# GpSimd second pass: staging of the per-tile affine coefficients moved two tiles ahead of the tile being normalised

A Trainium2 kernel in raw Bass, reviewed for correctness before it was run.

## The reference

~~~python
import numpy as np
import jax
import jax.numpy as jnp
def _softmax(x, axis=-1):
    return jax.nn.softmax(x, axis=axis)
def _gelu(x):
    return jax.nn.gelu(x, approximate=True)
def _silu(x):
    return jax.nn.silu(x)
def _sigmoid(x):
    return jax.nn.sigmoid(x)
def _layernorm(x, axis=-1, eps=1e-5):
    m = jnp.mean(x, axis=axis, keepdims=True)
    v = jnp.var(x, axis=axis, keepdims=True)
    return (x - m) / jnp.sqrt(v + eps)
def _scatter_add(tgt, idx, src, axis=0):
    return tgt.at[idx].add(src)
def _segment_sum(src, seg, n):
    return jax.ops.segment_sum(src, seg, n)
kernel_name = 'mk_conv_preact_d1_conv_nchw32_8ffce0'
def setup_inputs(seed: int = 0):
    np.random.seed(seed)
    _w = jnp.asarray
    def _rec_inputs():
        import jax
        import jax.numpy as jnp
        _gk = jax.random.key(seed)
        x = 7.572e-06 + 1 * jax.random.normal(jax.random.fold_in(_gk, 1), (4, 32, 384, 196), jnp.float32)
        return x
    x = _rec_inputs()
    def _L0_conv_setup():
        import jax, jax.numpy as jnp
        import numpy as np
        from jax import lax
        T, B, C, H, N = (4, 32, 384, 1536, 196)
        TAU = 1.5
        V_TH = 1.0
        EPS = 1e-05
        ALPHA = 2.0
        @jax.custom_vjp
        def spike_fn(v):
            return (v >= 0.0).astype(v.dtype)
        def _spike_fwd(v):
            return (spike_fn(v), v)
        def _spike_bwd(v, g):
            pi_half_alpha = np.pi / 2.0 * ALPHA
            grad = ALPHA / 2.0 / (1.0 + (pi_half_alpha * v) ** 2)
            return (g * grad,)
        spike_fn.defvjp(_spike_fwd, _spike_bwd)
        def lif(x_seq):
            def step(v, x):
                v = v + (x - v) / TAU
                s = spike_fn(v - V_TH)
                s_d = lax.stop_gradient(s)
                v = v * (1.0 - s_d)
                return (v, s)
            _, s_seq = lax.scan(step, jnp.zeros_like(x_seq[0]), x_seq)
            return s_seq
        def batchnorm(x, gamma, beta):
            mean = jnp.mean(x, axis=(0, 1, 3), keepdims=True)
            var = jnp.var(x, axis=(0, 1, 3), keepdims=True)
            g = gamma[None, None, :, None]
            b = beta[None, None, :, None]
            return g * (x - mean) * lax.rsqrt(var + EPS) + b
        key = jax.random.key(seed)
        ks = jax.random.split(key, 4)
        return {'x': jax.random.normal(ks[0], (T, B, C, N), jnp.float32), 'fc1_w': jax.random.normal(ks[1], (H, C), jnp.float32) / np.float32(np.sqrt(C)), 'fc1_b': jnp.zeros((H,), jnp.float32), 'fc1_gamma': jnp.ones((H,), jnp.float32), 'fc1_beta': jnp.zeros((H,), jnp.float32), 'fc2_w': jax.random.normal(ks[2], (C, H), jnp.float32) / np.float32(np.sqrt(H)), 'fc2_b': jnp.zeros((C,), jnp.float32), 'fc2_gamma': jnp.ones((C,), jnp.float32), 'fc2_beta': jnp.zeros((C,), jnp.float32)}
    _L0_conv_all = _L0_conv_setup()
    _L0_conv_in = {k: v for k, v in _L0_conv_all.items() if k in ('fc1_w', 'fc1_b', 'fc1_gamma', 'fc1_beta', 'fc2_w', 'fc2_b', 'fc2_gamma', 'fc2_beta', )}
    del _L0_conv_all
    return {
        "x": x,
        "L0_conv_fc1_w": _L0_conv_in["fc1_w"],
        "L0_conv_fc1_b": _L0_conv_in["fc1_b"],
        "L0_conv_fc1_gamma": _L0_conv_in["fc1_gamma"],
        "L0_conv_fc1_beta": _L0_conv_in["fc1_beta"],
        "L0_conv_fc2_w": _L0_conv_in["fc2_w"],
        "L0_conv_fc2_b": _L0_conv_in["fc2_b"],
        "L0_conv_fc2_gamma": _L0_conv_in["fc2_gamma"],
        "L0_conv_fc2_beta": _L0_conv_in["fc2_beta"],
    }
def reference(x, L0_conv_fc1_w, L0_conv_fc1_b, L0_conv_fc1_gamma, L0_conv_fc1_beta, L0_conv_fc2_w, L0_conv_fc2_b, L0_conv_fc2_gamma, L0_conv_fc2_beta):
    import jax
    import jax.numpy as jnp
    def _L0_conv_ref(x, fc1_w, fc1_b, fc1_gamma, fc1_beta, fc2_w, fc2_b, fc2_gamma, fc2_beta):
        import jax, jax.numpy as jnp
        import numpy as np
        from jax import lax
        T, B, C, H, N = (4, 32, 384, 1536, 196)
        TAU = 1.5
        V_TH = 1.0
        EPS = 1e-05
        ALPHA = 2.0
        @jax.custom_vjp
        def spike_fn(v):
            return (v >= 0.0).astype(v.dtype)
        def _spike_fwd(v):
            return (spike_fn(v), v)
        def _spike_bwd(v, g):
            pi_half_alpha = np.pi / 2.0 * ALPHA
            grad = ALPHA / 2.0 / (1.0 + (pi_half_alpha * v) ** 2)
            return (g * grad,)
        spike_fn.defvjp(_spike_fwd, _spike_bwd)
        def lif(x_seq):
            def step(v, x):
                v = v + (x - v) / TAU
                s = spike_fn(v - V_TH)
                s_d = lax.stop_gradient(s)
                v = v * (1.0 - s_d)
                return (v, s)
            _, s_seq = lax.scan(step, jnp.zeros_like(x_seq[0]), x_seq)
            return s_seq
        def batchnorm(x, gamma, beta):
            mean = jnp.mean(x, axis=(0, 1, 3), keepdims=True)
            var = jnp.var(x, axis=(0, 1, 3), keepdims=True)
            g = gamma[None, None, :, None]
            b = beta[None, None, :, None]
            return g * (x - mean) * lax.rsqrt(var + EPS) + b
        h = batchnorm(x, fc2_gamma, fc2_beta)
        h = lif(h)
        h = jnp.einsum('tbcn,hc->tbhn', h, fc1_w) + fc1_b[None, None, :, None]
        h = batchnorm(h, fc1_gamma, fc1_beta)
        h = lif(h)
        out = jnp.einsum('tbhn,ch->tbcn', h, fc2_w) + fc2_b[None, None, :, None]
        return out
    def _gn(v, G=16, eps=1e-5):
        B_, C_, H_, W_ = v.shape
        g = v.reshape(B_, G, C_ // G, H_, W_)
        m = jnp.mean(g, axis=(2, 3, 4), keepdims=True)
        s = jnp.var(g, axis=(2, 3, 4), keepdims=True)
        return ((g - m) / jnp.sqrt(s + eps)).reshape(v.shape)
    def _ln_c(v, eps=1e-6):
        m = jnp.mean(v, axis=1, keepdims=True)
        s = jnp.var(v, axis=1, keepdims=True)
        return (v - m) / jnp.sqrt(s + eps)
    def _ln_t(v, eps=1e-5):
        m = jnp.mean(v, axis=-1, keepdims=True)
        s = jnp.var(v, axis=-1, keepdims=True)
        return (v - m) / jnp.sqrt(s + eps)
    def _to_tokens(v):
        B_, C_, H_, W_ = v.shape
        return v.reshape(B_, C_, H_ * W_).transpose(0, 2, 1)
    def _from_tokens(t, like):
        B_, C_, H_, W_ = like.shape
        return t.transpose(0, 2, 1).reshape(B_, C_, H_, W_)
    x = x + _L0_conv_ref(_gn(x), L0_conv_fc1_w, L0_conv_fc1_b, L0_conv_fc1_gamma, L0_conv_fc1_beta, L0_conv_fc2_w, L0_conv_fc2_b, L0_conv_fc2_gamma, L0_conv_fc2_beta)
    return x
_drawn_inputs = setup_inputs
def setup_inputs(seed=0):
    import zlib
    import numpy as np
    out = dict(_drawn_inputs(seed))
    spreads = {'L0_conv_fc1_b': (0.0, 0.1),
     'L0_conv_fc1_gamma': (1.0, 0.2),
     'L0_conv_fc1_beta': (0.0, 0.1),
     'L0_conv_fc2_b': (0.0, 0.1),
     'L0_conv_fc2_gamma': (1.0, 0.2),
     'L0_conv_fc2_beta': (0.0, 0.1)}
    factors = {}
    for name, (base, spread) in spreads.items():
        noise = np.random.default_rng([zlib.crc32(name.encode()), seed]).standard_normal(out[name].shape)
        drawn = base * np.exp(spread * noise) if base else spread * noise
        out[name] = jnp.asarray(drawn.astype(out[name].dtype))
    for name, factor in factors.items():
        out[name] = (out[name] * factor).astype(out[name].dtype)
    return out
~~~

## The kernel before

This version passed the check below.

Parts that the change does not touch are left out, as marked.

~~~python
from contextlib import ExitStack
import concourse.bass as bass
from concourse import mybir
F32 = mybir.dt.float32
F16 = mybir.dt.float16
F8 = mybir.dt.float8e4
I32 = mybir.dt.int32
U32 = mybir.dt.uint32
ALU = mybir.AluOpType
ACT = mybir.ActivationFunctionType
AX = mybir.AxisListType
T, B, C, H, N = 4, 32, 384, 1536, 196
P = 128
PAIR = 2
G = B // PAIR
PN = PAIR * N
TN = T * PN
KC = C // P
HC = H // P
TOKENS = T * B * N
TAU = 1.5
EPS = 1e-5
XRING = 4
TOK = 112
NQ = TN // TOK // 2
KEPT_AFTER = (1, 3, 5, 6)
STRING = 4
SPIKE_WORDS = KC * TN // 4
AHEAD = 2
FIRST_KEPT = 2
HP = HC // 2
G1_JOBS = HC
G2_JOBS = KC
COVSCALE = 16384.0
def spiking_mlp(nc, x, fc1_w, fc1_b, fc1_gamma, fc1_beta, fc2_w, fc2_b, fc2_gamma, fc2_beta, out):
    with ExitStack() as ctx:
        def sb(name, shape, dt):
            return ctx.enter_context(nc.sbuf_tensor(name, shape, dt))
        def sem(name):
            return ctx.enter_context(nc.semaphore(name))
# ... lines 41 to 66 left out
        NS = G * T * KC
# ... lines 68 to 74 left out
        h_kept = nc.dram_tensor("h_kept", (HC, P, TN), F32, kind="Internal").ap()
        XT = T * KC * PN
        QW = 2 * C
        ARENA = XRING * XT + KC * PN + STRING * QW // 2
# ... lines 79 to 84 left out
        CW = C + 1
# ... lines 86 to 107 left out
        psum = ctx.enter_context(nc.psum_tensor("psum", [P, 8, 512], F32))
        halves = psum[:, :, :].rearrange("p (f t) (b n) -> p f (t b) n", f=2, b=PAIR)[:, :, :, 0:N]
        gram = [psum[:, 0, 0:C], psum[:, 1, 0:C - P], psum[:, 2, 0:C - 2 * P]]
        GN_BANK, RATE_BANK, KEPT_BANK = 7, 3, 3
# ... lines 112 to 159 left out
        def wait_first(eng, name, semaphore, value):
            eng.wait_ge(semaphore, value)
            if not isinstance(value, int):
                eng.sem_inc(waited[name], 1)
        def dram(a, t, g):
# ... lines 165 to 175 left out
        def _(sp):
# ... lines 177 to 184 left out
            for r in range(XRING):
                sp.wait_ge(x_free, G + r + 1)
                load_tile(r, r)
            def second_pass_moves(g, r, kept):
                if isinstance(g, int) and g == FIRST_KEPT + HC:
                    for n in range(2):
                        sp.wait_ge(kept_stored[n], 16 * 2 * HC)
                wait_first(sp, "sp", spikes1_ready, g + 1)
                sp.dma_start(spikes1_all[:, bass.ds(g * SPIKE_WORDS, SPIKE_WORDS)],
                             spikes1[:, r % 2, :, :].rearrange("p k n -> p (k n)").bitcast(U32)
                             ).then_inc(spikes1_kept[r % 2], 16)
                if not (isinstance(g, int) and g >= G - XRING):
                    load_tile(g + XRING, r)
                elif g == G - XRING:
                    sp.dma_start(w1_again, fc1_w.rearrange("(m p) c -> p m c", p=P)).then_inc(w_loaded[0], 16)
                if kept:
                    m = g - FIRST_KEPT
                    for t in range(T):
# ... lines 203 to 231 left out
        def _(act):
# ... lines 233 to 276 left out
            def keep_out(g, t):
                m = g - FIRST_KEPT
                act.wait_ge(kept_done, m * T + (t + 1))
                if not (isinstance(m, int) and m == 0 and t < 2):
                    act.wait_ge(kept_stored[t % 2], m * 32 + 16 * (t // 2))
                act.activation(h_stage[:, t % 2, :], psum[:, KEPT_BANK, 0:PN], ACT.Copy).then_inc(kept_read, 1)
            X_ROUND = 16 * T
            first = (G // XRING) * X_ROUND
            for g in range(AHEAD):
                for t in range(T):
                    normalise(g, g, first + X_ROUND, t)
            def second_pass_act(g, r, kept):
                more = not (isinstance(g, int) and g >= G - AHEAD)
                rounds = (g - r) * (X_ROUND // XRING) + (first + X_ROUND + (X_ROUND if r + AHEAD >= XRING else 0))
                for q in range(NQ):
                    turn_out(g, r, q)
                    if kept and q in KEPT_AFTER:
                        keep_out(g, KEPT_AFTER.index(q))
                    if more and q % 2 == 0:
                        normalise(g + AHEAD, (r + AHEAD) % XRING, rounds, q // 2)
            second_pass(act, second_pass_act)
            act.wait_ge(root_in, 3)
            act.activation(tiny[:, 3, :], tiny[:, 2, :], ACT.Sqrt).then_inc(root_out, 1)
            def hidden(s, m):
                wait_first(act, "act", g1_done, s * G1_JOBS + (m + 1))
                if isinstance(s, int) and s * HP + m // 2 < 2:
                    pass
                else:
# ... lines 305 to 308 left out
            def job_half(s, m):
                if isinstance(s, int) and s == 0:
                    return m % 2
                return (m + m // 4 + parity[0]) % 2
# ... lines 313 to 340 left out
        def _(dve):
# ... lines 342 to 377 left out
                return v.rearrange("p (s k) -> p s k", k=KC)
            def over_chunks(v):
                return v.unsqueeze(2).to_broadcast([P, G * T, KC])
            def over_slots(v):
                return v.unsqueeze(1).to_broadcast([P, G * T, KC])
            def newton_rsqrt(dst, var, tmp, n):
                dve.sem_inc(root_in, 1)
                dve.wait_ge(root_out, n)
                link(dve.reciprocal(dst, dst))
                link(dve.tensor_tensor(tmp, dst, dst, ALU.mult))
                link(dve.tensor_tensor(tmp, tmp, var, ALU.mult))
                link(dve.tensor_scalar(tmp, tmp, -0.5, 1.5, ALU.mult, ALU.add))
                link(dve.tensor_tensor(dst, dst, tmp, ALU.mult))
            dve.sem_inc(gn_sums, 1)
            sums = psum[:, GN_BANK, 0:G * T]
            dve.wait_ge(gn_sums, 2)
            link(dve.tensor_scalar(gn_mean, sums, 1.0 / C, None, ALU.mult))
            link(dve.tensor_tensor(by_chunk(mu), by_chunk(mu), over_chunks(gn_mean), ALU.subtract))
            link(dve.tensor_tensor(tmp_a, mu, mu, ALU.mult))
            link(dve.tensor_tensor(tmp_a, tmp_a, m2, ALU.add))
            dve.sem_inc(gn_sums, 1)
            dve.wait_ge(gn_sums, 4)
            link(dve.tensor_scalar(gn_var, sums, 1.0 / C, EPS, ALU.mult, ALU.add))
            newton_rsqrt(gn_rstd, gn_var, gn_tmp, 1)
            link(dve.tensor_tensor(by_chunk(mu), by_chunk(mu), over_chunks(gn_rstd), ALU.mult))
            bn_mean, bn_var, bn_rstd, bn_tmp, bn_scale = (tiny[:, i, 0:KC] for i in (1, 2, 3, 4, 5))
            link(dve.tensor_reduce(bn_mean, mu.rearrange("p (s k) -> p k s", k=KC), AX.X, ALU.add))
            link(dve.tensor_scalar(bn_mean, bn_mean, 1.0 / (G * T), None, ALU.mult))
            dve.tensor_tensor(gn_tmp, gn_rstd, gn_rstd, ALU.mult).then_inc(gn_squared, 1)
            link(dve.tensor_tensor(by_chunk(tmp_a), by_chunk(mu), over_slots(bn_mean), ALU.subtract))
            dve.wait_ge(gn_squared, 1)
            link(dve.tensor_tensor(by_chunk(tmp_b), by_chunk(m2), over_chunks(gn_tmp), ALU.mult))
            link(dve.tensor_tensor(tmp_a, tmp_a, tmp_a, ALU.mult))
            link(dve.tensor_tensor(tmp_a, tmp_a, tmp_b, ALU.add))
            link(dve.tensor_reduce(bn_var, tmp_a.rearrange("p (s k) -> p k s", k=KC), AX.X, ALU.add))
            link(dve.tensor_scalar(bn_var, bn_var, 1.0 / (G * T), EPS, ALU.mult, ALU.add))
            newton_rsqrt(bn_rstd, bn_var, bn_tmp, 2)
            dve.wait_ge(par_loaded, 96)
            link(dve.tensor_tensor(bn_scale, par2[:, 1, :], bn_rstd, ALU.mult))
            link(dve.scalar_tensor_tensor(out=gn_shift, in0=gn_mean, scalar=-1.0, in1=gn_rstd,
                                          op0=ALU.mult, op1=ALU.mult))
            for k in range(KC):
                a = affine1[:, :, k:T * KC:KC]
                b = affine1[:, :, T * KC + k:2 * T * KC:KC]
                link(dve.tensor_scalar(a, gn_rstd.rearrange("p (g t) -> p g t", g=G), bn_scale[:, k:k + 1],
                                       1.0 / TAU, ALU.mult, ALU.mult))
                link(dve.tensor_scalar(b, gn_shift.rearrange("p (g t) -> p g t", g=G), bn_mean[:, k:k + 1],
                                       bn_scale[:, k:k + 1], ALU.subtract, ALU.mult))
                link(dve.tensor_scalar(b, b, par2[:, 2, k:k + 1], 1.0 / TAU, ALU.add, ALU.mult))
            dve.sem_inc(affine1_ready, 1)
            KEEP = 1.0 - 1.0 / TAU
            HALF = KC * N
            def lif1(g, r):
                flat = [[x_ring[:, r, t, b, :, :].rearrange("p k n -> p (k n)") for b in range(PAIR)] for t in range(T)]
                state = [lif1_state[:, b * HALF:(b + 1) * HALF] for b in range(PAIR)]
                per_tile = 2 * PAIR * (T - 1)
                n = 0
                for t in range(T - 1):
                    if t == 0:
                        dve.wait_ge(y_act, g * T + (1 + XRING * T))
                        dve.wait_ge(y_pool, g * T + 1)
                    for b in range(PAIR):
                        if t > 0:
                            dve.wait_ge(lif1_step, g * per_tile + (n - 1))
                        dve.scalar_tensor_tensor(out=state[b], in0=flat[t][b], scalar=1.0, in1=flat[t][b],
                                                 op0=ALU.is_lt, op1=ALU.mult).then_inc(lif1_step, 1)
                        n += 1
                    dve.wait_ge(y_act, g * T + (t + 2 + XRING * T))
                    dve.wait_ge(y_pool, g * T + (t + 2))
                    for b in range(PAIR):
                        dve.wait_ge(lif1_step, g * per_tile + (n - 1))
                        dve.scalar_tensor_tensor(out=flat[t + 1][b], in0=state[b], scalar=KEEP, in1=flat[t + 1][b],
                                                 op0=ALU.mult, op1=ALU.add).then_inc(lif1_step, 1)
                        n += 1
                dve.wait_ge(turned, (g + 1) * NQ)
                dve.wait_ge(spikes1_kept[r % 2], kept_round(g, r))
                wait_first(dve, "dve", lif1_step, g * per_tile + n)
                dve.tensor_scalar(spikes1[:, r % 2, :, :].rearrange("p k (u n) -> p u k n", n=N),
                                  x_ring[:, r, :, :, :, :].rearrange("p t b k n -> p (t b) k n"),
                                  1.0, None, ALU.is_ge, saturate=False).then_inc(spikes1_ready, 1)
            def kept_round(g, r):
                return g * 8 - 8 * (r % 2) + 16
            dve.sem_inc(g2_read, 1)
            dve.sem_inc(spikes1_kept[0], 16)
            dve.sem_inc(spikes1_kept[1], 16)
            with dve.Fori(0, G // XRING) as i:
                for r in range(XRING):
                    lif1(i * XRING + r, r)
            dve.wait_ge(gram_step, G * NQ + STRING)
            rate = tiny[:, 6, 0:KC]
            for k in range(KC):
                dve.tensor_tensor(diag[:, k, :], gram[k][:, 0:P], ident[:, :], ALU.mult).then_inc(diag_ready, 1)
            dve.wait_ge(diag_ready, KC)
            link(dve.tensor_reduce(rate, diag, AX.X, ALU.add))
            link(dve.tensor_scalar(rate, rate, 1.0 / TOKENS, None, ALU.mult))
            dve.wait_ge(rates_ready, 1)
            link(dve.tensor_scalar(rate_row, psum[:, RATE_BANK, 0:C], COVSCALE / TOKENS, None, ALU.mult))
            for k in range(KC):
                link(dve.tensor_scalar(outer[:, k * P:C], rate_row[:, k * P:C], rate[:, k:k + 1], None, ALU.mult))
                if k < KC - 1:
                    dve.tensor_scalar(cov[:, k, C:CW], rate[:, k:k + 1], COVSCALE, None, ALU.mult)
                    link(dve.scalar_tensor_tensor(out=cov[:, k, k * P:C], in0=gram[k], scalar=COVSCALE / TOKENS,
                                                  in1=outer[:, k * P:C], op0=ALU.mult, op1=ALU.subtract))
                    link(dve.tensor_scalar(cov[:, k, (k + 1) * P:C], cov[:, k, (k + 1) * P:C], 2.0, None, ALU.mult))
                else:
                    dve.tensor_scalar(cov[:, k, C:CW], rate[:, k:k + 1], COVSCALE, None, ALU.mult)
                    link(dve.scalar_tensor_tensor(out=cov[:, k, k * P:C], in0=gram[k], scalar=COVSCALE / TOKENS,
                                                  in1=outer[:, k * P:C], op0=ALU.mult, op1=ALU.subtract))
                link(dve.tensor_copy(cov_hi[:, k, k * P:CW], cov[:, k, k * P:CW]))
                dve.tensor_tensor(cov_lo[:, k, k * P:CW], cov[:, k, k * P:CW], cov_hi[:, k, k * P:CW], ALU.subtract
                                  ).then_inc(cov_ready, 1)
            h_var, h_mean = tiny[:, 7, :], tiny[:, 8, :]
            dve.wait_ge(w_loaded[0], 32)
            for m in range(HC):
                dve.wait_ge(wcov_ready, m + 1)
                bank = 4 + m % 4
                if m >= 2:
                    dve.wait_ge(wcov_read, 2 * m - 2)
                dve.tensor_copy(h_mean[:, m:m + 1], psum[:, bank, C:CW]).then_inc(wcov_read, 1)
                dve.tensor_tensor_reduce(prod[:, m % 2, :].rearrange("p (k c) -> p k c", k=KC),
                                         psum[:, bank, 0:C].rearrange("p (k c) -> p k c", k=KC),
                                         w1_again[:, m, :].rearrange("p (c k) -> p k c", k=KC), 1.0, 0.0,
                                         ALU.mult, ALU.add, h_var[:, m:m + 1]).then_inc(wcov_read, 1)
            dve.wait_ge(wcov_read, 2 * HC)
            bias, gamma, beta = par1[:, 0, :], par1[:, 1, :], par1[:, 2, :]
            inv = scale1[:, 1, :]
            t2, t3, t4 = tiny[:, 2, :], tiny[:, 3, :], tiny[:, 4, :]
            for v in (h_var, h_mean):
                link(dve.tensor_tensor(v, v, inv, ALU.mult))
                link(dve.tensor_scalar(v, v, 1.0 / COVSCALE, None, ALU.mult))
            link(dve.tensor_tensor(h_mean, h_mean, bias, ALU.add))
            link(dve.tensor_scalar(t2, h_var, EPS, None, ALU.add))
            newton_rsqrt(t3, t2, t4, 3)
            link(dve.tensor_tensor(t3, t3, gamma, ALU.mult))
            link(dve.scalar_tensor_tensor(out=affine2[:, 0, :], in0=inv, scalar=1.0 / TAU, in1=t3,
                                          op0=ALU.mult, op1=ALU.mult))
            link(dve.tensor_tensor(t4, bias, h_mean, ALU.subtract))
            link(dve.tensor_tensor(t4, t4, t3, ALU.mult))
            link(dve.tensor_tensor(t4, t4, beta, ALU.add))
            link(dve.tensor_scalar(affine2[:, 1, :], t4, 1.0 / TAU, None, ALU.mult))
            dve.sem_inc(affine2_ready, 1)
            def lif2(s, q, slot):
                base = s * HP + q
                v = [hid[:, q % 2, :, t * PN:(t + 1) * PN] for t in range(T)]
                dve.wait_ge(g1_read, s * G1_JOBS + 2 * (q + 1))
                n = 0
                for t in range(T - 1):
                    dve.scalar_tensor_tensor(out=lif2_state, in0=v[t], scalar=1.0, in1=v[t],
                                             op0=ALU.is_lt, op1=ALU.mult).then_inc(lif2_step, 1)
                    n += 1
                    dve.wait_ge(lif2_step, base * 6 + n)
                    dve.scalar_tensor_tensor(out=v[t + 1], in0=lif2_state, scalar=KEEP, in1=v[t + 1],
                                             op0=ALU.mult, op1=ALU.add).then_inc(lif2_step, 1)
                    n += 1
                    if t < T - 2:
                        dve.wait_ge(lif2_step, base * 6 + n)
                if q == 0 and not (isinstance(s, int) and s < 2):
                    dve.wait_ge(g2_done, (s - 1) * G2_JOBS + 1)
                wait_first(dve, "dve", lif2_step, base * 6 + n)
                dve.tensor_scalar(spikes2[:, slot, 2 * q:2 * q + 2, :], hid[:, q % 2, :, :], 1.0, None, ALU.is_ge,
                                  saturate=False).then_inc(spikes2_ready, 1)
            def result(n, k, half):
                dve.wait_ge(g2_done, n * G2_JOBS + (k + 2))
                dve.wait_ge(resid_biased, n * G2_JOBS + (k + 1))
                dve.scalar_tensor_tensor(out=resid[:, :, k, :], in0=halves[:, half, :, :], scalar=scale2[:, 1, k:k + 1],
                                         in1=resid[:, :, k, :], op0=ALU.mult, op1=ALU.add).then_inc(g2_read, 1)
            def step(s, slot, first_result):
                for k in range(KC):
                    lif2(s, 2 * k, slot)
                    lif2(s, 2 * k + 1, slot)
                    result(s - 1, k, (first_result + k) % 2)
            for q in range(HP):
                lif2(0, q, 0)
            with dve.Fori(0, (G - 2) // 2) as i:
                for u in range(2):
                    step(i * 2 + (u + 1), (u + 1) % 2, u)
            step(G - 1, (G - 1) % 2, 0)
            for k in range(KC):
                result(G - 1, k, (1 + k) % 2)
        @block.gpsimd
        def _(pool):
            pool.memset(ones[:, :], 1.0).then_inc(consts_set, 1)
            pool.memset(ident[:, :], 0.0).then_inc(consts_set, 1)
            pool.memset(spikes_turned[:, 0, :, :], 0.0).then_inc(zeros_set, 1)
            pool.wait_ge(consts_set, 2)
            pool.affine_select(out=ident[:, :], in_=ident[:, :], compare_op=ALU.not_equal, fill=1.0, base=0,
                               pattern=[[-1, P]], channel_multiplier=1).then_inc(consts_set, 1)
            pool.wait_ge(consts_set, 3)
            pool.tensor_copy(ident8[:, :], ident[:, :], saturate=False).then_inc(consts_set, 1)
            for q in range(9 + HC):
                pool.wait_ge(w_hi_set, 2 * (q + 1))
                if q < 9:
                    cols, at_w = 512, (slice(None), q // 3, slice((q % 3) * 512, (q % 3 + 1) * 512))
                    high, low = w1_hi[at_w], w1_lo[at_w]
                else:
                    cols, high, low = C, w2_hi[:, q - 9, :], w2_lo[:, q - 9, :]
                pool.tensor_tensor(low, w_turned[:, q % 4, 0:cols], high, ALU.subtract).then_inc(w_lo_set, 1)
            pool.wait_ge(affine1_ready, 1)
            X_ROUND = 16 * T
            first = (G // XRING) * X_ROUND
            def second_pass_pool(g, r, kept):
                wait_first(pool, "pool", y_act, (g + 1) * T)
                pool.tensor_copy(affine1_now[:, r:r + 1, :], affine1[:, bass.ds(g, 1), :]).then_inc(affine1_copied, 1)
                wait_first(pool, "pool", affine1_copied, g + 1)
                wait_first(pool, "pool", x_loaded[r], (g - r) * (X_ROUND // XRING) + (first + X_ROUND))
                for t in range(T):
                    for k in (1, 2):
                        e = t * KC + k
                        ins = pool.tensor_scalar(x_ring[:, r, t, :, k, :], x_ring[:, r, t, :, k, :],
                                                 affine1_now[:, r, e:e + 1],
                                                 affine1_now[:, r, T * KC + e:T * KC + e + 1], ALU.mult, ALU.add)
                    ins.then_inc(y_pool, 1)
                if kept:
                    m = g - FIRST_KEPT
                    if not (isinstance(m, int) and m < 2):
                        wait_first(pool, "pool", kept_done, (m - 1) * T)
                    for w, half in enumerate((w1_hi, w1_lo)):
                        pool.tensor_copy(w_stage[:, r % 2, w, :, :], half[:, :, bass.ds(m * P, P)]
                                         ).then_inc(kept_weights, 1)
            second_pass(pool, second_pass_pool)
            def bring_back(s, slot):
                pool.tensor_copy(spikes1[:, slot, :, :].rearrange("p k n -> p (k n)").bitcast(U32),
                                 spikes1_all[:, bass.ds((s + 1) * SPIKE_WORDS, SPIKE_WORDS)]
                                 ).then_inc(spikes1_back, 1)
            def add_bias(n, k):
                wait_first(pool, "pool", resid_loaded, n * (16 * T) + 16 * T)
                pool.tensor_scalar(resid[:, :, k, :], resid[:, :, k, :], 1.0, par2[:, 0, k:k + 1], ALU.mult, ALU.add
                                   ).then_inc(resid_biased, 1)
            for r in range(2):
                pool.wait_ge(spikes1_kept[r], 16 * (G // 2 + 1))
            pool.wait_ge(turned, (G + 2) * NQ)
            bring_back(0, 0)
            bring_back(1, 1)
            def step(s, slot, more):
                for k in range(KC):
                    add_bias(s - 1, k)
                if more:
                    wait_first(pool, "pool", g1_done, s * G1_JOBS)
                    bring_back(s + 1, slot)
            with pool.Fori(0, (G - 4) // 2) as i:
                for u in range(2):
                    step(i * 2 + (u + 1), u, True)
            step(G - 3, 0, True)
            for s in (G - 2, G - 1, G):
                step(s, 0, False)
        @block.tensor
        def _(pe):
            pe.wait_ge(consts_set, 4)
            for q in range(9 + HC):
                if q >= 4:
                    pe.wait_ge(w_hi_set, 2 * (q - 3))
                if q < 9:
                    pe.wait_ge(w_scaled, 4 * (q % 3 + 1))
                    for i in range(4):
                        ins = pe.transpose(psum[:, q % 4, i * P:(i + 1) * P],
                                           w1_nat[:, 4 * (q % 3) + i, q // 3:C:KC], ident[:, :])
                else:
                    pe.wait_ge(w_scaled, HC + KC)
                    m = q - 9
                    for k in range(KC):
                        ins = pe.transpose(psum[:, q % 4, k * P:(k + 1) * P], w2_nat[:, k, m * P:(m + 1) * P],
                                           ident[:, :])
                ins.then_inc(w_transposed, 1)
            for n, v in enumerate((mu, tmp_a)):
                pe.wait_ge(gn_sums, 2 * n + 1)
                for k in range(KC):
                    ins = pe.matmul(psum[:, GN_BANK, 0:G * T], ones[:, :], v.rearrange("p (s k) -> p k s", k=KC)[:, k, :],
                                    start=(k == 0), stop=(k == KC - 1))
                ins.then_inc(gn_sums, 1)
            pe.wait_ge(zeros_set, 1)
            pe.wait_ge(w_hi_set, 2 * (9 + HC))
            for k in range(KC):
                ins = pe.matmul(gram[k], spikes_turned[:, 0, 0, 0:P], spikes_turned[:, 0, 1, k * P:C], start=True, stop=True)
            ins.then_inc(gram_step, STRING)
            pe.sem_inc(turned, 2 * NQ)
            pe.sem_inc(g2_done, 1)
            def turn(g, r, q):
                place = r * NQ + q
                wait_first(pe, "pe", turned_ready, g * NQ + (q + 1))
                for i in range(2):
                    for k in range(KC):
                        o = (2 * q + i) * TOK
                        ins = pe.matmul(psum[0:TOK, 4 + 2 * (place % 2) + i, k * P:(k + 1) * P],
                                        spikes1[:, r % 2, k, o:o + TOK], ident8[:, :], start=True, stop=True)
                ins.then_inc(turned, 1)
            def add_gram(g, r, q):
                place = (r * NQ + q) % STRING
                wait_first(pe, "pe", turned_ready, g * NQ + (q + 3))
                for i in range(2):
                    for k in range(KC):
                        ins = pe.matmul(gram[k], spikes_turned[0:TOK, place, i, k * P:(k + 1) * P],
                                        spikes_turned[0:TOK, place, i, k * P:C], start=False, stop=True,
                                        skip_group_check=True)
                ins.then_inc(gram_step, 1)
            def keep_product(g, r, t):
                m = g - FIRST_KEPT
                if t == 0:
                    wait_first(pe, "pe", kept_weights, m * 2 + 2)
                if not (isinstance(m, int) and m == 0 and t == 0):
                    wait_first(pe, "pe", kept_read, m * T + t)
                n = 0
                for w in range(2):
                    for k in range(KC):
                        ins = pe.matmul(psum[:, KEPT_BANK, 0:PN], w_stage[:, r % 2, w, k, :],
                                        spikes_tile0[:, k, t * PN:(t + 1) * PN], start=(n == 0), stop=(n == 2 * KC - 1))
                        n += 1
                ins.then_inc(kept_done, 1)
            def second_pass_pe(g, r, kept):
                wait_first(pe, "pe", spikes1_ready, g + 1)
                if isinstance(g, int) and g == FIRST_KEPT:
                    pe.wait_ge(spikes1_kept[0], 32)
                for q in range(NQ):
                    turn(g, r, q)
                    if q >= 1:
                        add_gram(g, r, q - 1)
                    if kept and q in KEPT_AFTER[:-1]:
                        keep_product(g, r, KEPT_AFTER.index(q))
                add_gram(g, r, NQ - 1)
                if kept:
                    keep_product(g, r, T - 1)
            second_pass(pe, second_pass_pe)
            pe.wait_ge(diag_ready, KC)
            pe.wait_ge(kept_read, HC * T)
            pe.matmul(psum[:, RATE_BANK, 0:C], ones[:, :], diag.rearrange("p k c -> p (k c)"), start=True, stop=True
                      ).then_inc(rates_ready, 1)
            pe.wait_ge(w_lo_set, 9 + HC)
            pe.wait_ge(turned_ready, G * NQ + 2)
            for m in range(HC):
                if m >= 4:
                    pe.wait_ge(wcov_read, 2 * (m - 3))
                for k in range(KC):
                    if m == 0:
                        pe.wait_ge(cov_ready, k + 1)
                    for w in (w1_hi, w1_lo):
                        for cv in (cov_hi, cov_lo):
                            ins = pe.matmul(psum[:, 4 + m % 4, k * P:CW], w[:, k, m * P:(m + 1) * P], cv[:, k, k * P:CW],
                                            start=(k == 0 and w is w1_hi and cv is cov_hi), stop=(k == KC - 1),
                                            skip_group_check=True)
                ins.then_inc(wcov_ready, 1)
            def first_product(s, m, half, slot):
                n = 0
                for w in (w1_hi, w1_lo):
                    for k in range(KC):
                        for t in range(T):
                            ins = pe.matmul(halves[:, half, t * PAIR:(t + 1) * PAIR, :], w[:, k, m * P:(m + 1) * P],
                                            spikes1[:, slot, k, t * PN:(t + 1) * PN],
                                            start=(n == 0), stop=(n == 2 * KC - 1))
                        n += 1
                ins.then_inc(g1_done, 1)
            def second_product(k, half, slot):
                n = 0
                for w in (w2_hi, w2_lo):
                    for m in range(HC):
                        for t in range(T):
                            ins = pe.matmul(halves[:, half, t * PAIR:(t + 1) * PAIR, :], w[:, m, k * P:(k + 1) * P],
                                            spikes2[:, slot, m, t * PN:(t + 1) * PN],
                                            start=(n == 0), stop=(n == 2 * HC - 1))
                        n += 1
                ins.then_inc(g2_done, 1)
            pe.wait_ge(spikes1_back, 1)
            for m in range(HC):
                if m == 1:
                    pe.wait_ge(wcov_read, 2 * HC)
                if m >= 2:
                    pe.wait_ge(g1_read, m - 1)
                first_product(0, m, m % 2, 0)
            def step(s, slot, first_half):
                wait_first(pe, "pe", spikes1_back, s + 1)
                j = 0
                for k in range(KC):
                    for i in range(4):
                        m = 4 * k + i
                        if j == 0:
                            wait_first(pe, "pe", g1_read, s * G1_JOBS)
                        elif i == 1 and k > 0:
                            wait_first(pe, "pe", g2_read, (s - 1) * G2_JOBS + (k + 1))
                        elif i == 0:
                            wait_first(pe, "pe", g1_read, s * G1_JOBS + m)
                        elif j == 1:
                            wait_first(pe, "pe", g2_read, (s - 1) * G2_JOBS + 1)
                        else:
                            wait_first(pe, "pe", g1_read, s * G1_JOBS + (m - 1))
                        first_product(s, m, (first_half + j) % 2, slot)
                        j += 1
                    if k == 0:
                        wait_first(pe, "pe", spikes2_ready, s * HP)
                    wait_first(pe, "pe", g1_read, s * G1_JOBS + (4 * k + 3))
                    second_product(k, (first_half + j) % 2, 1 - slot)
                    j += 1
            with pe.Fori(0, (G - 2) // 2) as i:
                for u in range(2):
                    step(i * 2 + (u + 1), (u + 1) % 2, u)
            for s in (G - 1, G):
                for k in range(KC):
                    if k == 0:
                        pe.wait_ge(spikes2_ready, s * HP)
                        pe.wait_ge(g1_read, (G - 1) * G1_JOBS)
                    pe.wait_ge(g2_read, (s - 1) * G2_JOBS + k)
                    second_product(k, (s - (G - 1) + k) % 2, (s - 1) % 2)
_INS = ["x", "L0_conv_fc1_w", "L0_conv_fc1_b", "L0_conv_fc1_gamma", "L0_conv_fc1_beta",
        "L0_conv_fc2_w", "L0_conv_fc2_b", "L0_conv_fc2_gamma", "L0_conv_fc2_beta"]
def kernel(**inputs):
    import numpy as np
    import concourse.bacc as bacc
# ... lines 782 to 784 left out
    for name in _INS:
        a = np.ascontiguousarray(inputs[name])
        arrays[f"in_{name}"] = a
        args.append(nc.dram_tensor(f"in_{name}", a.shape, mybir.dt.from_np(a.dtype), kind="ExternalInput").ap())
    args.append(nc.dram_tensor("out_0", (T, B, C, N), F32, kind="ExternalOutput").ap())
# ... lines 790 to 793 left out
~~~

## The change

ScalarE normalises tiles `AHEAD` = 2 in front of the rest of the second pass, but GpSimd copied a tile's coefficients into `affine1_now` only when it reached that tile itself. The change splits the copy into `copy_affine`, issues tiles 0 and 1 up front, and then issues tile g+2 at the start of GpSimd's work on tile g. ScalarE should then find its scale and shift already staged and no longer wait for GpSimd to finish the previous tile. Slots, semaphores and wait formulas stay the same.

~~~diff
--- before.py
+++ after.py
@@ -574,11 +574,16 @@
                 pool.tensor_tensor(low, w_turned[:, q % 4, 0:cols], high, ALU.subtract).then_inc(w_lo_set, 1)
             pool.wait_ge(affine1_ready, 1)
             X_ROUND = 16 * T
             first = (G // XRING) * X_ROUND
-            def second_pass_pool(g, r, kept):
+            def copy_affine(g, r):
                 wait_first(pool, "pool", y_act, (g + 1) * T)
                 pool.tensor_copy(affine1_now[:, r:r + 1, :], affine1[:, bass.ds(g, 1), :]).then_inc(affine1_copied, 1)
+            for g in range(AHEAD):
+                copy_affine(g, g)
+            def second_pass_pool(g, r, kept):
+                if not (isinstance(g, int) and g >= G - AHEAD):
+                    copy_affine(g + AHEAD, (r + AHEAD) % XRING)
                 wait_first(pool, "pool", affine1_copied, g + 1)
                 wait_first(pool, "pool", x_loaded[r], (g - r) * (X_ROUND // XRING) + (first + X_ROUND))
                 for t in range(T):
                     for k in (1, 2):
~~~

## The check

The check is the build for the chip, then a run in the instruction-level simulator with its race detector on. The run must end, and the outputs must be finite and agree with the reference within bounds. The ways it can end:

A. it passes
B. a data race: two accesses to the same memory (SBUF, PSUM or DRAM) that nothing orders, a PSUM bank conflict among them
C. a semaphore race: a wait that different increments can meet, or an increment or clear that is not ordered with a wait and can change what the wait sees
D. deadlock or hang: instructions wait on each other for ever, whether the build finds the cycle, the simulator stops, or the run times out
E. NaN or inf turns up in an output or on the way
F. wrong values: finite, but they differ from the reference by more than the check allows
G. a read of memory that was never written or still holds another tile's data, or an access out of bounds
H. the build refuses the kernel: no space, an operand or instruction that the hardware rules do not allow, or a check of the builder such as low-precision accumulation
I. the chip stops the program with an error

## The review, before the run

G = 16, T = 4 and XRING = 4, so `affine1_now` has four slots. Each slot is written by GpSimd and read by GpSimd as pointer scalars. ScalarE's `normalise` is among the omitted lines; it is taken to read the slot as well.

**Counts.** Copies 0 and 1 come from the prologue and copies 2 to 15 from iterations 0 to 13. Iterations 14 and 15 are skipped by `g >= G - AHEAD`. That makes 16 increments of `affine1_copied` in tile order, so `affine1_copied >= g + 1` still means that copy g has landed. The read-after-write on the slot is safe.

**Indices.** `(r + AHEAD) % XRING` is the slot of tile g+2. The largest index is 15, inside `affine1`. `affine1_ready` precedes every copy. Safe.

**ScalarE against the overwrite.** DVE's `g * T + (1 + XRING * T)` shows that `y_act` has a baseline of 16. Copy g+2 waits for `y_act >= (g + 3) * T`, which is 4(g−1) normalise steps past the baseline. Tiles up to g−2 are therefore normalised, and g−2 is the slot's previous owner. This order is exact.

**Deadlock.** Iteration g now needs ScalarE to have normalised tile g−2, which happens in ScalarE's iteration g−4. That needs spikes, turns and kept weights of tile g−4, all of which rest on GpSimd's iteration g−4 or earlier. The prologue and iterations 0 and 1 need `y_act` of 4, 8, 12 and 16, all within the baseline. No cycle.

**ScalarE running earlier.** The x ring slot is still guarded by the `x_loaded` round. The load into it follows `spikes1_ready` of the slot's former tile. Safe.

**GpSimd against its own overwrite.** This is the weakest place. Iteration g−2 reads `affine1_now[:, r, e:e + 1]` in eight `tensor_scalar` instructions. Copy g+2, now at the head of iteration g, writes that same slot. Example: tile 0 reads slot 0 in iteration 0, and copy 4 writes slot 0 in iteration 2.

The old code closed this pair by accident. Copy g followed the wait `affine1_copied >= g` of iteration g−1. That wait proved copy g−1 complete, and copy g−1 came after the reads of tile g−4 in program order.

In the new code, iteration g−1 waits for copy g−1, which was issued back in iteration g−3. That is before the reads of iteration g−2, so it proves nothing about them. The other waits fall short too:
- `y_act` speaks only for ScalarE; through `turn_out` it reaches back to GpSimd's tile g−4.
- `x_loaded` for tile g−1 reaches back to tile g−5.
- `kept_done >= (m - 1) * T` in iteration g−1 reaches tile g−3, one tile short.

No wait on `y_pool` by GpSimd exists. Only GpSimd's issue order separates these reads from the write.

On silicon each Q7 core finishes its own share of an instruction before it starts the next. The scalars and the copy use the same partitions, so the values should survive. The risk lies in whether the race detector accepts program order alone.

The kernel suggests that it does not. DVE double-buffers the discarded output `prod[:, m % 2, :]` and waits on its own `wcov_read` at `2 * m - 2`, purely for a same-engine rewrite. Off TensorE, no same-engine rewrite without a completion wait is visible elsewhere. This evidence is about write after write; for write after read it is indirect.

**Write after write on the slot.** Copy g−2 was waited for in iteration g−2. Safe.

**Semaphore uniqueness.** `affine1_copied` is raised only by GpSimd in the code shown. The waits on `y_act` keep their formula. Safe.

**Numerics, PSUM, dtypes, uninitialised reads.** The same values pass through the same instructions, and no bank is touched. Safe.

Chances: A 0.42, B 0.50, C 0.02, D 0.02, E 0.005, F 0.015, G 0.005, H 0.01, I 0.005.

Forecast: B

## The result

The version failed with a data race.

~~~text
RaceCondition: Single-core race (core 0)
WRITE(affine1_now) without proper synchronization with prior op READ(affine1_now) which is Pool instruction #35, but this WRITE is only synchronized with Pool instructions through #33.
Prior Instruction I-3349 :  PL TensorScalarPtr wait:S[x_loaded0]>=320 out=[dt.float32@arena_set+196:[[21528, 128], [588, 2], [1, 196]]] in=[dt.float32@arena_set+196:[[21528, 128], [588, 2], [1, 196]], dt.float32@affine1_now_set+1:[[96, 128], [1, 1]], dt.float32@affine1_now_set+13:[[96, 128], [1, 1]]] op0=AluOpType.mult reverse0=False op1=AluOpType.add reverse1=False apply_transpose=False is_tensor_scalar_addr=False is_scalar_tensor_tensor=False is_tensor_tensor_scan=False negate_second_output=False 
Current Instruction I-3370 :  PL TensorCopy wait:S[y_act]>=20 out=[dt.float32@affine1_now_set:[[96, 128], [1, 24]]] in=[dt.float32@affine1_set+96:[[384, 128], [1, 24]]]  update:S[affine1_copied]++1
~~~

## The repair

A later version passed the same check. Against the failing version:

~~~diff
--- before.py
+++ after.py
@@ -571,18 +571,20 @@
                     high, low = w1_hi[at_w], w1_lo[at_w]
                 else:
                     cols, high, low = C, w2_hi[:, q - 9, :], w2_lo[:, q - 9, :]
                 pool.tensor_tensor(low, w_turned[:, q % 4, 0:cols], high, ALU.subtract).then_inc(w_lo_set, 1)
             pool.wait_ge(affine1_ready, 1)
             X_ROUND = 16 * T
             first = (G // XRING) * X_ROUND
             def copy_affine(g, r):
                 wait_first(pool, "pool", y_act, (g + 1) * T)
+                if not (isinstance(g, int) and g < XRING):
+                    wait_first(pool, "pool", y_pool, (g - (XRING - 1)) * T)
                 pool.tensor_copy(affine1_now[:, r:r + 1, :], affine1[:, bass.ds(g, 1), :]).then_inc(affine1_copied, 1)
             for g in range(AHEAD):
                 copy_affine(g, g)
             def second_pass_pool(g, r, kept):
                 if not (isinstance(g, int) and g >= G - AHEAD):
                     copy_affine(g + AHEAD, (r + AHEAD) % XRING)
                 wait_first(pool, "pool", affine1_copied, g + 1)
                 wait_first(pool, "pool", x_loaded[r], (g - r) * (X_ROUND // XRING) + (first + X_ROUND))
                 for t in range(T):
~~~

## Why

**What the message names.** The prior read waits for `S[x_loaded0]>=320`. With G = 16, `first` is (16/4)·64 = 256 and `X_ROUND` is 64, so 320 is the `x_loaded[r]` wait of tile 0. Its scalars are `affine1_now_set+1` and `+13`. These are `e` = 1 and `T * KC + e` = 13 in slot 0, so the read is the first `tensor_scalar` of tile 0 (t = 0, k = 1).

The write waits for `S[y_act]>=20`, which is `(g + 1) * T` for g = 4. It reads `affine1_set+96`, which is 4·24. So it is copy 4 going into slot 0. The new line `copy_affine(g + AHEAD, (r + AHEAD) % XRING)` issues it at the head of GpSimd's iteration 2.

**Order on GpSimd after the change:**
- Prologue: copies 0 and 1.
- Iteration 0: copy 2, wait `affine1_copied` >= 1, the eight reads of slot 0.
- Iteration 1: copy 3, wait `affine1_copied` >= 2, the eight reads of slot 1.
- Iteration 2: wait `y_act` >= 20, then copy 4 into slot 0.

Before copy 4, the furthest GpSimd instruction whose completion GpSimd has waited for is copy 1. That copy was issued before tile 0's reads. The `y_act` wait concerns ScalarE and reaches no further than tile 0's normalisation; the lines of `normalise` are not printed, but the message's "through #33" shows that this wait brings no completion of the read. Only issue order therefore separates the reads of slot 0 from copy 4, and for such a pair on GpSimd the detector does not count issue order alone.

"Only synchronized with Pool instructions through #33", against a read at #35, fits copy 1 as #33 and copy 2 as #34. That mapping holds if stand-alone waits carry no number, which the message does not settle.

**Why the old version passed.** There, copy g−1 was issued after the reads of every tile up to g−2. Iteration g−1 waited for that copy before copy g was issued. One wait meant for a read after write thus also covered the write after read on slot `g % XRING`. Moving the copies two tiles ahead kept the wait's formula but detached it from those reads.

**The repair.** Two lines are added in `copy_affine`, and both belong to the fault. `wait_first(pool, "pool", y_pool, (g - (XRING - 1)) * T)` makes copy g wait until GpSimd has finished g−3 tiles. `y_pool` rises once per t, so four times per tile, on the k = 2 instruction that follows k = 1. DVE's `y_pool` wait of `g * T + 1` shows that the count has no baseline. Copy 4 waits for 4, which is exactly tile 0, the slot's former owner.

The guard `g < XRING` exempts copies 0 to 3, whose slots have no earlier reader.

The wait cannot deadlock on GpSimd's own order. The awaited increments come from iteration g−4, and the wait stands in iteration g−2. Tile g−3's work lies between them, so the look-ahead is kept.

This supplies a completion the write really needs in the detector's terms. It does not hide the pair. The repaired version passed the same check.

**Not settled.** The detector reported one pair. By the printed lines, every copy from 4 to 15 has the same gap after the change, but only copy 4 was shown. Whether the change made the kernel faster, before or after the repair, is not shown.

## On a chip

Probably only the checker objects: the skill's GPSIMD Engine Reference says a core starts the next instruction once it has finished its own share, and here the scalars and the copy lie on the same partitions, so the same core would do both in order. That page warns about partitions a different core wrote and does not treat overwriting a pointer scalar, and no run on a chip is shown.

## The review in hindsight

The review was right and named the pair the tool reported, down to the example: "tile 0 reads slot 0 in iteration 0, and copy 4 writes slot 0 in iteration 2". The deciding step was asking which completion each remaining wait proves: "In the new code, iteration g−1 waits for copy g−1, which was issued back in iteration g−3. That is before the reads of iteration g−2, so it proves nothing about them." It then closed the side routes (`y_act`, `x_loaded`, `kept_done`) with tile numbers. Finding that "No wait on `y_pool` by GpSimd exists" pointed at the semaphore the repair uses.

The 0.42 left on A came from one open question, whether the detector accepts program order within GpSimd. The review called its own evidence for that indirect, which was fair. The run answers it: a Pool write was flagged against a Pool read for want of a wait.

## What to carry to other kernels

When a producer is moved ahead in a ring of slots, recheck both directions for each slot: that readers wait for the new write, and that the write waits for the slot's last readers. A wait that stays textually the same may lose a second guarantee once the instruction behind its increment has moved. In this check, a read and a later overwrite on the same GpSimd queue were reported as a race where no completed wait covered the read, so issue order alone was not enough.
